# Graph edge attention, polynomial linear attention and expert routing over nodes

A Trainium2 kernel in raw Bass, and a series of changes to it. Each change is traced through the code, then its result is given.

The kernel projects 49 tiles of 128 nodes, sorts the 200000 edges by key, and then runs an edge phase of 440 steps arranged as 110 laps of four. In each step Pool gathers 512 table rows into `G`, DVE builds the one-hot block `OH`, PE forms row scores, DVE forms `eb`, ACT exponentiates it, DVE scales the gathered rows into `Gw`, PE sums them, and DVE adds the sum into `agg`. Most per-step buffers have two or four slots, and the row sums and row scores of a step share PSUM bank 1 or 2 by step parity. Feature products for a second attention are interleaved into the same laps, and a last phase runs normalisation, a router and eight experts. Each engine runs its own instruction stream, and hand-counted semaphores such as `z_done`, `w_done`, `gw_done`, `agg_made` and `agg_added` order the streams.

## The inputs

The reference program's inputs, by name, type and shape:

~~~text
x: float32 [6250, 256]
src: int32 [200000]
dst: int32 [200000]
L0_gnn_W: float32 [256, 256]
L0_gnn_attn_fc: float32 [4, 128]
L0_gnn_ln_gamma: float32 [256]
L0_gnn_ln_beta: float32 [256]
L0_gnn_ffn_w: float32 [256, 256]
L0_gnn_ffn_b: float32 [256]
L0_mix_Wqkv: float32 [768, 256]
L0_mix_bqkv: float32 [768]
L0_mix_Wproj: float32 [256, 256]
L0_mix_bproj: float32 [256]
L0_mix_temperature: float32 [1, 8, 1, 1]
L0_ffn_gamma: float32 [256]
L0_ffn_beta: float32 [256]
L0_ffn_Wr: float32 [256, 8]
L0_ffn_br: float32 [8]
L0_ffn_W1: float32 [8, 256, 512]
L0_ffn_b1: float32 [8, 512]
L0_ffn_W2: float32 [8, 512, 256]
L0_ffn_b2: float32 [8, 256]
~~~

## The kernel

This version passes the check below. Parts that the changes do not touch are left out, as marked.

~~~python
import math
from contextlib import ExitStack
import numpy as np
import concourse.bass as bass
from concourse import mybir
F32 = mybir.dt.float32
I32 = mybir.dt.int32
BF16 = mybir.dt.bfloat16
ALU = mybir.AluOpType
ACT = mybir.ActivationFunctionType
AX = mybir.AxisListType
P = 128
N = 6250
C = 256
E = 200000
NT = -(-N // P)
NP = NT * P
LAST = N - (NT - 1) * P
GH, GD = 4, 64
TW = C + GH
MH, MD = 8, 32
V1 = MD + 1
XD = MD + MD // 2
PAIRS = MH // 2
KVW = 2 * XD + 2 * V1
MAIN = MD // 2 * MD
TAIL = MD // 2 + MD + 1
FCH = MAIN // P
HEAD2 = 64
XE, HID = 8, 512
GT = 7
NG = NT // GT
TOK = GT * P
SEQ = 11
KEYS = 1 << SEQ
LEVELS = SEQ + 7
ROWBITS = 13
KEYTOP = 0x08000000
PADKEY = KEYTOP | ((1 << ROWBITS) - 1) << ROWBITS
EP = 125
EF = E // EP
U = 4
GE = U * P
NGR = -(-E // GE)
STEPS = -(-(NGR + NT - 1) // 4) * 4
LAPS = STEPS // 4
AGT = STEPS - NGR + 1
PLAN = 512
BIG = float(2.0 ** 100)
ROOM = 30800
SWAP1, SWAP2 = 32, 38
LATE = 5
LN_EPS = 1e-5
SCALE = float(MD) ** 0.25
# ... lines 55 to 57 left out
class At:
    def __init__(self, lap, slot, per):
        self.lap, self.slot, self.per = lap, slot, per
    @property
    def n(self):
        return self.lap * self.per + self.slot
    def __add__(self, d):
        s = self.slot + d
        return At(self.lap + s // self.per, s % self.per, self.per)
    def fixed(self):
        return isinstance(self.lap, int)
    def inside(self, end):
        return not self.fixed() or self.n < end
    def after(self, n):
        return not self.fixed() or self.n >= n
class Order:
    def __init__(self, engine, sem, idle=None):
        self.engine, self.sem, self.idle, self.count = engine, sem, idle, 0
    def mark(self, instruction):
        instruction.then_inc(self.sem, 1)
        self.count = self.count + 1
    def settle(self, alone=True):
        self.engine.wait_ge(self.sem, self.count)
        if self.idle is not None and alone:
            self.engine.sem_inc(self.idle, 1)
    def then(self, instruction, alone=True):
        self.mark(instruction)
        self.settle(alone)
    def laps(self, lap, base, per):
        self.count = base + lap * per
def build(nc, t):
    ctx = ExitStack()
    with ctx:
        _build(nc, t, ctx)
def _build(nc, t, ctx):
    def sb(name, shape, dt=F32):
        return ctx.enter_context(nc.sbuf_tensor(name, shape, dt))
    def sem(name):
        return ctx.enter_context(nc.semaphore(name))
    def over(ap, pattern, offset=0):
        return bass.AP(ap.tensor, ap.offset + offset, [list(ap.ap[0])] + [list(x) for x in pattern])
    table = nc.dram_tensor("table", [NP, TW], F32).ap()
    q_dram = nc.dram_tensor("q_dram", [NP, MH * XD], F32).ap()
    kv_dram = nc.dram_tensor("kv_dram", [NP, PAIRS, KVW], F32).ap()
    mix_dram = nc.dram_tensor("mix_dram", [NP, C], F32).ap()
    sorted_dram = nc.dram_tensor("sorted_dram", [P * KEYS // GE, GE], I32).ap()
    ident = sb("ident", [P, P])
    agg = sb("agg", [P, AGT, TW])
    sd_tab = sb("sd_tab", [P, NT, 2 * GH])
    row_tab = sb("row_tab", [P, NT, 2 * GH])
# ... lines 108 to 111 left out
    OHT = sb("OHT", [P, 4, U, P], BF16)
# ... lines 113 to 128 left out
    def carve(*shape, at=None):
# ... lines 130 to 139 left out
        elif len(shape) == 4:
            v = v.rearrange("p (a b c d) -> p a b c d", a=shape[0], b=shape[1], c=shape[2])
        return v
    key = [carve(KEYS), carve(KEYS)]
    flip = carve(8)
# ... lines 145 to 159 left out
    kvs = carve(2, PAIRS, KVW)
    whs = carve(2, TW)
    small = carve(2, 48)
    half = carve(2 * MH)
# ... lines 164 to 171 left out
    G = carve(4, U, TW)
    Gw = carve(2, U, TW)
    OH = carve(4, U, P)
    eb = carve(2, 3, U * GH)
    feat = carve(2, 2, MAIN)
    feat_tail = carve(2, 2, HEAD2)
# ... lines 178 to 220 left out
    pbank = [ctx.enter_context(nc.psum_tensor(f"bank{i}", [P, 512], F32)) for i in range(8)]
# ... lines 222 to 259 left out
    oht_copied = sem("oht_copied")
    s_made = sem("s_made")
    z_done = sem("z_done")
    w_done = sem("w_done")
    gw_done = sem("gw_done")
    agg_made = sem("agg_made")
    agg_added = sem("agg_added")
    unit_loaded = [sem(f"unit_loaded{i}") for i in range(4)]
    feat_done = sem("feat_done")
# ... lines 269 to 289 left out
    s_w4e = sem("s_w4e")
    g_loaded = sem("g_loaded")
    x4_loaded = sem("x4_loaded")
    var_ready = sem("var_ready")
    rstd_ready = sem("rstd_ready")
    tr_ready = sem("tr_ready")
    tr_made = sem("tr_made")
    tr_copied = sem("tr_copied")
    ff_made = sem("ff_made")
    ff_copied = sem("ff_copied")
    logt_made = sem("logt_made")
    log_copied = sem("log_copied")
    log_made = sem("log_made")
    rexp_ask = sem("rexp_ask")
    rexp_done = sem("rexp_done")
    eps_ask = sem("eps_ask")
    eps_done = sem("eps_done")
    h_made = sem("h_made")
    h_copied = sem("h_copied")
    ye_made = sem("ye_made")
    ye_done = sem("ye_done")
    out_ready = sem("out_ready")
    out_stored = sem("out_stored")
    out_last = sem("out_last")
    x4_ask = sem("x4_ask")
    kv_parts = sem("kv_parts")
    wfull_ready = sem("wfull_ready")
    wt_made = sem("wt_made")
    wt_copied = sem("wt_copied")
    b2_made = sem("b2_made")
    b2_done = sem("b2_done")
    KL = -(-NT // 4)
    LAPS_K = PAIRS * KL
    assert NT % 4 == 1 and LAPS_K + NT < LAPS - 1
    def alone(engine, s, value):
        engine.wait_ge(s, value)
        engine.sem_inc(idle, 1)
    def w_bank(k):
        return pbank[1 + k.slot % 2][:, 320:320 + U * GH].rearrange("p (u h) -> p u h", u=U)
    block = ctx.enter_context(nc.Block())
    @block.sync
    def _(sp):
        sp.wait_ge(s_vconst, 1)
        sp.dma_start(key[0][0:EP, 0:EF].bitcast(I32), t["src"].rearrange("(p f) -> p f", p=EP)).then_inc(s_edges_in, 16)
        sp.dma_start(key[1][0:EP, 0:EF].bitcast(I32), t["dst"].rearrange("(p f) -> p f", p=EP)).then_inc(s_edges_in, 16)
        def store_tile(a):
            rows = bass.ds(a.n * P, P)
            sp.wait_ge(proj_copied, a.n + 1)
            sp.dma_start(table[rows, :], whs[:, a.slot, :]).then_inc(st_out[a.slot], 16)
            sp.wait_ge(qkn_done, a.n + 1)
            sp.dma_start(q_dram[rows, :], qs[:, a.slot, :]).then_inc(st_out[a.slot], 16)
            sp.dma_start(kv_dram[rows, :, :], kvs[:, a.slot, :, :]).then_inc(st_out[a.slot], 16)
        def stores(first, end):
            with sp.Fori(first // 2, end // 2) as i:
                store_tile(At(i, 0, 2))
                store_tile(At(i, 1, 2))
        swaps = [0]
        def swap(bit):
            swaps[0] += 1
            sp.wait_ge(s_swap_ask, swaps[0])
            w = 32 << (bit - 5)
            for p0 in range(0, P, 2 * w):
                sp.dma_start(key[1][p0:p0 + w, :], key[0][p0 + w:p0 + 2 * w, :]).then_inc(s_swap, 16)
                sp.dma_start(key[1][p0 + w:p0 + 2 * w, :], key[0][p0:p0 + w, :]).then_inc(s_swap, 16)
        store_tile(At(0, 0, 2))
        store_tile(At(0, 1, 2))
        stores(2, SWAP1)
        swap(5)
        stores(SWAP1, SWAP2)
        swap(6)
        swap(5)
        stores(SWAP2, NT - 1)
        store_tile(At(NT // 2, 0, 2))
        sp.wait_ge(s_sorted, 1)
        sp.dma_start(sorted_dram.rearrange("(p g) e -> p (g e)", p=P), key[0][:, :].bitcast(I32)).then_inc(s_sorted_out, 16)
        sp.wait_ge(s_sorted_out, 16)
# ... lines 366 to 370 left out
        def load_k(pair, j, s):
            if isinstance(j, int) and j == 0:
                if pair:
                    sp.wait_ge(kv_parts, NT * pair)
            else:
                sp.wait_ge(kv_parts, NT * pair + 4 * j + s - 3)
            sp.dma_start(unit_in[:, s, :], kv_dram[bass.ds((4 * j + s) * P, P), pair, :]).then_inc(unit_loaded[s], 16)
        def load_q(q, s):
            if isinstance(q, int) and q == 0:
                sp.wait_ge(kv_parts, NT * PAIRS)
            else:
                sp.wait_ge(feat_done, 3 * (NT * PAIRS + 4 * q + s - 3))
            sp.dma_start(unit_in[:, s, 0:2 * XD], q_dram[bass.ds(q * P, P), s * 2 * XD:(s + 1) * 2 * XD]).then_inc(unit_loaded[s], 16)
        def store_mix(q):
            sp.wait_ge(mix_copied, q + 1)
            sp.dma_start(mix_dram[bass.ds(q * P, P), :], mixo[:, :]).then_inc(mix_stored, 16)
# ... lines 387 to 435 left out
        def store_out(a):
            sp.wait_ge(out_ready, a.n + 1)
            sp.dma_start(t["out"][bass.ds(a.n * TOK, TOK), :].rearrange("(a p) n -> p a n", p=P), ga[a.slot][:, :, :]).then_inc(out_stored, 16)
# ... lines 439 to 449 left out
    def _(pool):
# ... lines 451 to 492 left out
        for h in range(GH):
            for part, col in ((1, h), (0, GH + h)):
                pool.dma_start(a_blk[GD * (h % 2):GD * (h % 2) + GD, h // 2, col:col + 1],
                               t["attn_fc"][h, part * GD:(part + 1) * GD].rearrange("(n a) -> n a", a=1), allow_slow_non_contiguous=True).then_inc(s_w, 16)
                n += 1
        pool.wait_ge(s_w, 16 * n)
        o.then(pool.tensor_scalar(fac[:, 0:MH], fac[:, 0:MH], SCALE * SCALE, None, ALU.mult))
        o.then(pool.memset(fac[:, MH:2 * MH], SCALE))
        def normalise_x(a):
            s = a.slot
            v = small[:, s, :]
            alone(pool, stats_done, a.n + 1)
            o.then(pool.tensor_scalar(v[:, 2:3], v[:, 1:2], 1.0 / C, LN_EPS, ALU.mult, ALU.add), alone=False)
            o.then(pool.tensor_tensor(v[:, 3:4], v[:, 2:3], half[:, 0:1], ALU.pow))
            if a.after(2):
                alone(pool, xt_made, a.n - 1)
            pool.tensor_scalar(xn[:, s, :], xb[:, s, :], v[:, 0:1], v[:, 3:4], ALU.add, ALU.mult).then_inc(xn_done, 1)
        def normalise_qk(a):
# ... lines 511 to 525 left out
            if a.after(2):
                pool.wait_ge(st_out[s], 48 * (a.lap))
            rb = r.unsqueeze(2).to_broadcast([P, 2 * MH, MD])
            q2 = qs[:, s, :].rearrange("p (h d) -> p h d", d=XD)
            k2 = over(kvs[:, s, 0, :], [[KVW, PAIRS], [XD, 2], [1, MD]])
# ... lines 531 to 541 left out
        def tile1(a):
            if a.inside(NT - 2):
                normalise_x(a + 2)
            normalise_qk(a)
        PER = 15
# ... lines 547 to 568 left out
        def take_index(k):
            if k.after(4):
                alone(pool, gathered[k.slot], 16 * U * k.lap)
            pool.tensor_copy(ixbuf[:, k.slot, :].bitcast(I32), col_step[:, bass.ds(k.n, 1), :].rearrange("p a u -> p (a u)")).then_inc(idx_ready, 1)
        def gather(k):
            if (k + 1).inside(STEPS):
                take_index(k + 1)
            if k.after(4):
                pool.wait_ge(gw_done, k.n - 3)
            alone(pool, idx_ready, k.n + 1)
            for u in range(U):
                pool.indirect_dma_start(G[:, k.slot, u, :], None, table,
                                        bass.IndirectOffsetOnAxis(ap=ixbuf[:, k.slot, u:u + 1].bitcast(I32), axis=0)
                                        ).then_inc(gathered[k.slot], 16)
# ... lines 583 to 598 left out
    def _(act):
# ... lines 600 to 602 left out
        def load_x(a):
            if a.after(2):
                act.wait_ge(xn_done, a.n - 1)
            if a.fixed() and a.n == NT - 1:
                act.dma_start(xb[0:LAST, a.slot, :], t["x"][(NT - 1) * P:N, :]).then_inc(x_loaded[a.slot], 16)
            else:
                act.dma_start(xb[:, a.slot, :], t["x"][bass.ds(a.n * P, P), :]).then_inc(x_loaded[a.slot], 16)
        def stats(a):
            s = a.slot
            act.wait_ge(x_loaded[s], 16 * (a.lap + 1))
            if a.after(2):
                act.wait_ge(xn_done, a.n - 1)
            o.then(act.activation(junk[:, 0, :], xb[:, s, :], ACT.Copy, scale=-1.0 / C, accum_out=small[:, s, 0:1]))
            act.activation(junk[:, 1, :], xb[:, s, :], ACT.Square, bias=small[:, s, 0:1],
                           accum_out=small[:, s, 1:2]).then_inc(stats_done, 1)
            act.wait_ge(stats_done, a.n + 1)
        def copy_xt(a):
            s = a.slot
            act.wait_ge(xt_made, a.n + 1)
            if a.after(2):
                act.wait_ge(proj_made, a.n - 1)
            act.activation(xnT[:, s, :, :].rearrange("p c n -> p (c n)"), pbank[0 + s][:, 0:2 * P], ACT.Copy).then_inc(xt_copied, 1)
        def copy_proj(a):
# ... lines 626 to 632 left out
            o.mark(act.activation(kvs[:, s, :, 2 * XD:KVW], pbank[4 + s][:, 0:MH * V1].rearrange("p (a e) -> p a e", a=PAIRS), ACT.Copy))
            o.mark(act.activation(whs[:, s, :], pbank[6 + s][:, 0:TW], ACT.Copy))
            o.mark(act.activation(sd_tab[:, bass.ds(a.n, 1), :].rearrange("p a n -> p (a n)"), pbank[6 + s][:, C:WIDTH1], ACT.Copy))
            o.settle()
            act.sem_inc(proj_copied, 1)
        def tile1(a):
            if a.inside(NT - 3):
                load_x(a + 3)
            if a.inside(NT - 2):
                stats(a + 2)
            if a.inside(NT - 1):
                copy_xt(a + 1)
            copy_proj(a)
        PER = 6
        act.wait_ge(s_const, 2)
        load_x(At(0, 0, 2))
        load_x(At(0, 1, 2))
        stats(At(0, 0, 2))
        stats(At(0, 1, 2))
        load_x(At(1, 0, 2))
        copy_xt(At(0, 0, 2))
        tile1(At(0, 0, 2))
        tile1(At(0, 1, 2))
        base = o.count
        with act.Fori(1, NT // 2 - 2) as i:
            o.laps(i - 1, base, 2 * PER)
            tile1(At(i, 0, 2))
            tile1(At(i, 1, 2))
        o.count = base + 2 * PER * (NT // 2 - 3)
        for n in range(NT - 5, NT):
            tile1(At(n // 2, n % 2, 2))
        act.wait_ge(s_plan, 1)
        act.wait_ge(s_rowtab, 1)
        def copy_oht(k):
            s = k.slot
            if k.after(4):
                act.wait_ge(s_made, k.n - 3)
            i = act.value_load(istep[0:1, bass.ds(k.n, 1)], min_val=0, max_val=AGT - 1)
            o.mark(act.activation(rowt[:, s, :], row_pl[:, bass.ds(i, 1), :, :].rearrange("p a b n -> p (a b n)"), ACT.Copy))
            act.wait_ge(oht_made, k.n + 1)
            o.mark(act.activation(OHT[:, s, :, :].rearrange("p u n -> p (u n)"), pbank[0][:, :], ACT.Copy))
            o.settle()
            act.sem_inc(oht_copied, 1)
        def exps(k):
            act.wait_ge(z_done, k.n + 1)
            if k.after(2):
                act.wait_ge(agg_added, k.n - 1)
            e = eb[:, k.slot % 2, 2, :].rearrange("p (u h) -> p u h", u=U)
            act.activation(w_bank(k), e, ACT.Exp).then_inc(w_done, 1)
            act.activation(Gw[:, k.slot % 2, :, C:TW], e, ACT.Exp).then_inc(w_done, 1)
        def lap(i, mode="", q=None):
            for s in range(4):
                k = At(i, s, 4)
                if (k + 2).inside(STEPS):
                    copy_oht(k + 2)
                if mode == "q" and s == 0 and not (isinstance(q, int) and q == 0):
                    copy_yst(q - 1)
                if (k + 1).inside(STEPS):
                    exps(k + 1)
                if mode == "q":
                    q_part(q, s)
        def copy_yt():
            act.activation(yT[:, :, :].rearrange("p c n -> p (c n)"), pbank[6][:, 0:2 * P], ACT.Copy).then_inc(yt_copied, 1)
        def copy_yst(q):
            act.wait_ge(y_made, 4 * q + 4)
            for p0 in (0, 64):
                o.mark(act.activation(ysT[p0:p0 + V1, :], pbank[7][p0:p0 + V1, :], ACT.Copy))
            o.settle()
            act.sem_inc(yst_copied, 1)
        def copy_mix(q):
            act.wait_ge(mix_made, q + 1)
            if not isinstance(q, int) or q > 0:
                act.wait_ge(mix_stored, 16 * q)
            act.activation(mixo[:, :], pbank[6][:, 0:C], ACT.Copy).then_inc(mix_copied, 1)
        def q_part(q, s):
            first = isinstance(q, int) and q == 0
            for j in range(3):
                n = 12 * q + 3 * s + j
                act.wait_ge(ft_made, n + 1)
                if j == 0 and (not first or s >= 2):
                    act.wait_ge(y_made, 4 * q + s - 1)
                lo, w = 4 * j, min(4, 2 * FCH + 1 - 4 * j)
                act.activation(featT[:, s % 2, lo:lo + w, :].rearrange("p c n -> p (c n)"),
                               pbank[3 + j][:, 0:w * P], ACT.Copy).then_inc(ft_copied, 1)
            if not first and s == 2:
                act.wait_ge(yt_made, q)
                copy_yt()
            if not first and s == 3:
                copy_mix(q - 1)
        copy_oht(At(0, 0, 4))
        copy_oht(At(0, 1, 4))
        exps(At(0, 0, 4))
        PER = 8
        for pair in range(PAIRS):
            l0 = pair * KL
            lap(l0)
            base = o.count
            with act.Fori(l0 + 1, l0 + KL - 1) as i:
                o.laps(i - (l0 + 1), base, PER)
                lap(i)
            o.count = base + PER * (KL - 2)
            lap(l0 + KL - 1)
            act.wait_ge(kv_parts, NT * (pair + 1))
            if pair:
                act.wait_ge(kvc_made, 2 * pair)
            o.mark(act.activation(kvT[:, 0:512], pbank[5][:, :], ACT.Copy))
            for p0 in (MAIN, MAIN + HEAD2):
                o.mark(act.activation(kvT[:, p0:p0 + HEAD2], pbank[6][:, 0:HEAD2], ACT.Copy))
            o.settle()
            act.sem_inc(kvt_copied, 1)
        lap(LAPS_K, "q", 0)
        base = o.count
        with act.Fori(LAPS_K + 1, LAPS_K + NT) as i:
            o.laps(i - (LAPS_K + 1), base, PER + 2)
            lap(i, "q", i - LAPS_K)
        o.count = base + (PER + 2) * (NT - 1)
        copy_yst(NT - 1)
        act.wait_ge(yt_made, NT)
        copy_yt()
        copy_mix(NT - 1)
        base = o.count
        with act.Fori(LAPS_K + NT, LAPS - 1) as i:
            o.laps(i - (LAPS_K + NT), base, PER)
            lap(i)
        o.count = base + PER * (LAPS - 1 - LAPS_K - NT)
        lap(LAPS - 1)
        act.wait_ge(w_done, 2 * STEPS)
        act.sem_inc(s_act3_end, 1)
        act.wait_ge(s_w4, 16 * S4_LOADS)
        def copy_transposed(a, ph):
            for j in range(4):
                act.wait_ge(tr_made, (2 * a.n + ph) * 4 + j + 1)
                for c in range(2):
                    w = min(2, GT - 2 * j)
                    o.mark(act.activation(xT[a.slot][:, c, 2 * j * P:(2 * j + w) * P], pbank[j % 2][:, c * 2 * P:(c * 2 + w) * P], ACT.Copy))
                o.settle()
                act.sem_inc(tr_copied, 1)
        def prepare(a, part):
            if part == 0:
                act.wait_ge(eps_ask, a.n + 1)
                act.activation(den[:, :, :], den[:, :, :], ACT.Exp).then_inc(eps_done, 1)
            if part == 2:
                copy_transposed(a, 0)
            if part == 5:
                copy_transposed(a, 1)
        def copy_logits(a):
            act.wait_ge(logt_made, a.n + 1)
            flat = wT[0:XE, :, :].rearrange("p a n -> p (a n)")
            for hf in range(2):
                o.mark(act.activation(flat[:, hf * (TOK // 2):(hf + 1) * (TOK // 2)], pbank[hf][0:XE, 0:TOK // 2], ACT.Identity, bias=br[0:XE, 0:1]))
            o.settle()
            act.sem_inc(log_copied, 1)
        def exp_router(a):
            act.wait_ge(rexp_ask, a.n + 1)
            act.activation(rt[:, 7, :, 0], rt[:, 7, :, 0], ACT.Exp).then_inc(rexp_done, 1)
        def experts(a, ahead=True):
            for e in range(XE):
                if ahead:
                    prepare(a + 1, e)
                for c in range(4):
                    for hf in range(2):
                        n = (a.n * XE + e) * 8 + 2 * c + hf
                        act.wait_ge(h_made, n + 1)
                        if c == 0 and hf == 0 and (e or a.after(1)):
# ... lines 797 to 817 left out
    def _(dve):
# ... lines 819 to 856 left out
        def swap32():
            nonlocal cur
            o.then(dve.transpose(key[1 - cur][:, :], key[cur][:, :]))
            cur = 1 - cur
# ... lines 861 to 941 left out
        o.mark(dve.tensor_copy(row_tab[:, :, 0:GH], sd_tab[:, :, GH:2 * GH]))
        o.then(dve.tensor_tensor(sh, sd_tab[:, :, GH:2 * GH], dmax[:].unsqueeze(1).to_broadcast([P, NT, GH]), ALU.add))
        o.then(dve.scalar_tensor_tensor(sh, sh, 0.2, sh, ALU.mult, ALU.max))
        o.then(dve.memset(row_pl[:, :, :, :], 0.0))
# ... lines 946 to 958 left out
        o.mark(dve.memset(neg3[:, :, 0:GH], -BIG))
        o.mark(dve.memset(neg3[:, :, GH:2 * GH], 0.0))
        dve.wait_ge(qkn_done, NT)
        for i in range(2):
            dve.wait_ge(st_out[i], 48 * ((NT + 1 - i) // 2))
        o.then(dve.memset(coef[:, 0:1], 1.0 / N))
        o.mark(dve.memset(coef[0:MD, 0:1], 0.5 / N))
        h = MD // 2
        for p0 in (0, HEAD2):
            o.mark(dve.memset(coef[p0 + MD:p0 + HEAD2, 1:2], SCALE ** 4 / N))
            o.mark(dve.memset(coef[p0:p0 + MD, 1:2], SCALE ** 2 / N))
            o.settle()
            o.mark(dve.memset(coef[p0 + MD:p0 + MD + h, 1:2], SCALE ** 2 / N))
            o.mark(dve.memset(coef[p0:p0 + h, 1:2], 1.0 / N))
        o.then(dve.memset(feat_tail[:, :, :, :], 0.0))
        o.mark(dve.memset(feat_tail[:, :, :, TAIL - 1:TAIL], 1.0))
        o.mark(dve.memset(kv_tail[:, :, :], 0.0))
        o.mark(dve.memset(ysT[:, :], 0.0))
        o.mark(dve.memset(zmax[:], -3e38))
        o.mark(dve.memset(agg[:], 0.0))
        o.settle()
        dve.sem_inc(s_plan, 1)
        dve.sem_inc(s_rowtab, 1)
        def one_hot(k):
            s = k.slot
            if k.after(4):
                dve.wait_ge(agg_made, k.n - 3)
            dve.tensor_tensor(OH[:, s, :, :], iota_f[:].unsqueeze(1).to_broadcast([P, U, P]),
                              row_step[:, bass.ds(k.n, 1), :].rearrange("p a u -> p (a u)").unsqueeze(2).to_broadcast([P, U, P]),
                              ALU.is_equal).then_inc(oh_done, 1)
        def scores(k):
            s, h = k.slot, k.slot % 2
            ps = pbank[1 + h][:, 512 - 8 * U:512].rearrange("p (u n) -> p u n", u=U)
            z, lk, e = (eb[:, h, j, :].rearrange("p (u n) -> p u n", u=U) for j in range(3))
            dve.wait_ge(s_made, k.n + 1)
            dve.wait_ge(gathered[s], 16 * U * (k.lap + 1))
            if k.after(2):
                dve.wait_ge(w_done, 2 * (k.n - 1))
            o.then(dve.tensor_tensor(z, ps[:, :, 0:GH], G[:, s, :, C:TW], ALU.add))
            o.then(dve.scalar_tensor_tensor(lk, z, 0.2, z, ALU.mult, ALU.max))
            o.mark(dve.tensor_tensor(zmax[:], zmax[:], lk, ALU.max))
            dve.tensor_tensor(e, lk, ps[:, :, GH:2 * GH], ALU.subtract).then_inc(z_done, 1)
        def weigh(k):
            s, h = k.slot, k.slot % 2
            dve.wait_ge(w_done, 2 * (k.n + 1))
            over_h = w_bank(k).unsqueeze(3).to_broadcast([P, U, GH, GD])
            dve.tensor_tensor(Gw[:, h, :, 0:C].rearrange("p u (h d) -> p u h d", h=GH),
                              G[:, s, :, 0:C].rearrange("p u (h d) -> p u h d", h=GH), over_h, ALU.mult).then_inc(gw_done, 1)
        def row_tile(k):
            return dve.value_load(istep[0:1, bass.ds(k.n, 1)], min_val=0, max_val=AGT - 1)
        def add(k, i):
            dve.wait_ge(agg_made, k.n + 1)
            if (k + 2).inside(STEPS):
                dve.wait_ge(s_made, k.n + 3)
            if k.after(1):
                alone(dve, agg_added, k.n)
            row = agg[:, bass.ds(i, 1), :].rearrange("p a n -> p (a n)")
            dve.tensor_tensor(row, row, pbank[1 + k.slot % 2][:, 0:TW], ALU.add).then_inc(agg_added, 1)
        def features(unit, s, loads, used):
            dve.wait_ge(unit_loaded[s], 16 * loads)
            used()
            f, ft = feat[:, s % 2, :, :], feat_tail[:, s % 2, :, :]
            x = unit_in[:, s, :]
            h = MD // 2
            dve.tensor_tensor(f.rearrange("p h (d i) -> p h d i", i=MD), over(x, [[XD, 2], [0, h], [1, MD]]),
                              over(x, [[XD, 2], [1, h], [1, MD]]), ALU.mult).then_inc(feat_done, 1)
            dve.tensor_tensor(ft[:, :, 0:h], over(x, [[XD, 2], [1, h]]), over(x, [[XD, 2], [1, h]], h), ALU.mult).then_inc(feat_done, 1)
            dve.tensor_copy(ft[:, :, h:h + MD], over(x, [[XD, 2], [1, MD]])).then_inc(feat_done, 1)
        def k_features(pair, j, s):
            def used():
                if isinstance(j, int) and j == 0 and s < 2:
                    if pair:
                        dve.wait_ge(kv_parts, NT * pair)
                else:
                    dve.wait_ge(kv_parts, NT * pair + 4 * j + s - 1)
            per_pair = KL if s == 0 else KL - 1
            features(NT * pair + 4 * j + s, s, per_pair * pair + j + 1, used)
        def q_features(q, s):
            def used():
                if isinstance(q, int) and q == 0 and s < 2:
                    dve.wait_ge(kv_parts, NT * PAIRS)
                else:
                    dve.wait_ge(ft_made, 3 * (4 * q + s - 1))
            per_pair = KL if s == 0 else KL - 1
            features(NT * PAIRS + 4 * q + s, s, per_pair * PAIRS + q + 1, used)
        def normalise_y(q):
            dve.wait_ge(untr_made, q + 1)
            y3 = over(pbank[6][:, :], [[64, MH], [1, V1]])
            o.then(dve.reciprocal(yrec[:, :], y3[:, :, 0]))
            if not isinstance(q, int) or q > 0:
                dve.wait_ge(yt_made, q)
            o.then(dve.tensor_tensor(ysb[:, :].rearrange("p (h d) -> p h d", h=MH), y3[:, :, 1:V1],
                                     yrec[:, :].unsqueeze(2).to_broadcast([P, MH, MD]), ALU.mult))
            dve.sem_inc(y_done, 1)
        def lap(i, extra=None):
            for s in range(4):
                k = At(i, s, 4)
                weigh(k)
                if k.after(1):
                    tile = row_tile(k + -1)
                if extra is not None:
                    extra(s)
                if k.after(1):
                    add(k + -1, tile)
                if (k + 1).inside(STEPS):
                    scores(k + 1)
                if (k + 3).inside(STEPS):
                    one_hot(k + 3)
        def q_extra(q):
            def extra(s):
                q_features(q, s)
                if s == 1 and not (isinstance(q, int) and q == 0):
                    normalise_y(q - 1)
            return extra
        one_hot(At(0, 0, 4))
        one_hot(At(0, 1, 4))
        one_hot(At(0, 2, 4))
        scores(At(0, 0, 4))
        STEP = 3
        for pair in range(PAIRS):
            l0 = pair * KL
            lap(l0, lambda s: k_features(pair, 0, s))
            base = o.count
            per = 4 * STEP
            with dve.Fori(1, KL - 1) as j:
                o.laps(j - 1, base, per)
                lap(j + l0, lambda s: k_features(pair, j, s))
            o.count = base + per * (KL - 2)
            lap(l0 + KL - 1, lambda s: k_features(pair, KL - 1, s) if s == 0 else None)
            for half_ in range(2):
                dve.wait_ge(kvc_made, 2 * pair + half_ + 1)
                if half_ == 0:
                    for c in range(FCH):
                        src = over(pbank[7][:, :], [[HEAD2, 2], [1, V1]], c * P)
                        o.mark(dve.tensor_scalar(kvm[:, 2 * pair:2 * pair + 2, c, :], src, coef[:, 0:1] if c == 0 else 1.0 / N, None, ALU.mult))
                else:
                    for p0 in (0, HEAD2):
                        o.mark(dve.tensor_scalar(kv_tail[p0:p0 + TAIL, pair, p0:p0 + V1], pbank[7][p0:p0 + TAIL, p0:p0 + V1], coef[p0:p0 + TAIL, 1:2], None, ALU.mult))
                o.settle()
                dve.sem_inc(kvc_copied, 1)
        lap(LAPS_K, q_extra(0))
        base = o.count
        per = 4 * STEP + 2
# ... lines 1102 to 1113 left out
        add(At(LAPS - 1, 3, 4), row_tile(At(LAPS - 1, 3, 4)))
        dve.wait_ge(agg_added, STEPS)
        o.then(dve.tensor_reduce(dmax[:], zmax[:].rearrange("p u h -> p h u"), AX.X, ALU.max))
        dve.sem_inc(s_edges_end, 1)
        dve.wait_ge(s_w4, 16 * S4_LOADS)
        dve.wait_ge(s_mall, 2)
        def variance(src):
            for j in range(GT):
                o.mark(dve.bn_stats(st[:, j, :], src[:, j, :]))
            alone(dve, vord_s, o.count)
            for j in range(GT):
                o.mark(dve.bn_aggr(mv[:, j, :], st[:, j, :]))
            o.settle()
            o.then(dve.tensor_scalar(mv[:, :, 1], mv[:, :, 1], LN_EPS, None, ALU.add))
            dve.sem_inc(var_ready, 1)
        def norm(g, n, src, dst, gamma=None, beta=None):
            dve.wait_ge(rstd_ready, 3 * g + n + 1)
            for j in range(GT):
                o.mark(dve.tensor_scalar(dst[:, j, :], src[:, j, :], mv[:, j, 0:1], rs[:, j:j + 1], ALU.subtract, ALU.mult))
            o.settle()
            if gamma is not None:
                o.then(dve.tensor_tensor(dst, dst, gamma.unsqueeze(1).to_broadcast([P, GT, C]), ALU.mult))
                o.then(dve.tensor_tensor(dst, dst, beta.unsqueeze(1).to_broadcast([P, GT, C]), ALU.add))
        L, eq, r1, m1, r2, m2, tmp, w = (rt[:, j, :, :] for j in range(8))
        def top(values, mask, best):
            o.then(dve.tensor_reduce(best[:, :, 0], values, AX.X, ALU.max))
            o.then(dve.tensor_tensor(eq, values, best[:, :, 0:1].to_broadcast([P, GT, XE]), ALU.is_equal))
            o.then(dve.tensor_tensor(eq, eq, dsp[:, 32:40].unsqueeze(1).to_broadcast([P, GT, XE]), ALU.mult))
            o.then(dve.tensor_reduce(best[:, :, 1], eq, AX.X, ALU.max))
            o.then(dve.tensor_tensor(mask, eq, best[:, :, 1:2].to_broadcast([P, GT, XE]), ALU.is_equal))
        def prepare(a, part):
            g, x = a.n, ga[a.slot]
            tiles = bass.ds(g * GT, GT)
            if part == 0:
                o.then(dve.tensor_tensor(den[:, :, :], mxs[:].unsqueeze(1).to_broadcast([P, GT, GH]), row_tab[:, tiles, GH:2 * GH], ALU.subtract))
                dve.sem_inc(eps_ask, 1)
                dve.wait_ge(eps_done, g + 1)
                o.then(dve.tensor_scalar(den[:, :, :], den[:, :, :], 1e-15, None, ALU.mult))
                o.then(dve.tensor_tensor(den[:, :, :], den[:, :, :], agg[:, tiles, C:TW], ALU.add))
                o.then(dve.reciprocal(den[:, :, :], den[:, :, :]))
                if a.after(2):
                    dve.wait_ge(out_stored, 16 * (g - 1))
                for hh in range(GH):
                    o.mark(dve.tensor_tensor(x[:, :, hh * GD:(hh + 1) * GD], agg[:, tiles, hh * GD:(hh + 1) * GD],
                                             den[:, :, hh:hh + 1].to_broadcast([P, GT, GD]), ALU.mult))
                o.settle()
                dve.wait_ge(g_loaded, 32 * g + 16)
# ... lines 1161 to 1166 left out
            if part == 3:
# ... lines 1168 to 1175 left out
                if a.fixed() and g == 0:
                    dve.wait_ge(s_wb, 16)
                o.then(dve.tensor_tensor(gb[:, :, :], gb[:, :, :], b_proj.unsqueeze(1).to_broadcast([P, GT, C]), ALU.add))
                dve.wait_ge(g_loaded, 32 * g + 32)
                o.then(dve.tensor_tensor(gb[:, :, :], gb[:, :, :], gc[:, :, :], ALU.add))
# ... lines 1181 to 1203 left out
        def router_weights(a):
            dve.wait_ge(rexp_done, a.n + 1)
            o.then(dve.tensor_scalar(r1[:, :, 2], w[:, :, 0], 1.0, None, ALU.add))
            o.then(dve.reciprocal(r1[:, :, 3], r1[:, :, 2]))
            o.then(dve.tensor_tensor(r1[:, :, 4], r1[:, :, 3], w[:, :, 0], ALU.mult))
            o.mark(dve.tensor_tensor(m1, m1, r1[:, :, 3:4].to_broadcast([P, GT, XE]), ALU.mult))
            o.mark(dve.tensor_tensor(m2, m2, r1[:, :, 4:5].to_broadcast([P, GT, XE]), ALU.mult))
            o.settle()
            o.then(dve.tensor_tensor(wfull[a.slot], m1, m2, ALU.add))
            dve.sem_inc(wfull_ready, 1)
# ... lines 1214 to 1247 left out
    def _(pe):
# ... lines 1249 to 1255 left out
        def transpose_x(a):
            s = a.slot
            pe.wait_ge(xn_done, a.n + 1)
            if a.after(2):
                pe.wait_ge(xt_copied, a.n - 1)
            for c in range(2):
                ins = pe.transpose(pbank[s][:, c * P:(c + 1) * P], xn[:, s, c * P:(c + 1) * P], ident[:])
            ins.then_inc(xt_made, 1)
# ... lines 1264 to 1276 left out
        def tile1(a):
            if a.inside(NT - 1):
                transpose_x(a + 1)
            project(a)
# ... lines 1281 to 1306 left out
        def open_kv():
            for bnk, w in ((5, MAIN), (6, HEAD2)):
                z = zero_b[:].unsqueeze(1).to_broadcast([P, 4, P]) if w == MAIN else zero_b[:, 0:w]
                pe.matmul(pbank[bnk][:, 0:w], zero_b[:], z, start=True, stop=False, skip_group_check=True)
        def transpose_oh(k):
            s = k.slot
            pe.wait_ge(oh_done, k.n + 1)
            if k.after(1):
                pe.wait_ge(oht_copied, k.n)
            for u in range(U):
                ins = pe.transpose(pbank[0][:, u * P:(u + 1) * P], OH[:, s, u, :], ident[:])
            ins.then_inc(oht_made, 1)
        def row_scores(k):
# ... lines 1320 to 1326 left out
            for u in range(U):
                for j in range(4):
                    ins = pe.matmul(out[:, u * w:(u + 1) * w], OHT[:, s, u, :], rowt[:, s, j * w:(j + 1) * w],
                                    start=False, stop=(j == 3), skip_group_check=True)
            ins.then_inc(s_made, 1)
        def sum_rows(k):
            s, h = k.slot, k.slot % 2
            pe.wait_ge(gw_done, k.n + 1)
            if k.after(2):
                pe.wait_ge(agg_added, k.n - 1)
            for u in range(U):
                ins = pe.matmul(pbank[1 + h][:, 0:TW], OH[:, s, u, :], Gw[:, h, u, :], start=(u == 0), stop=(u == U - 1))
            ins.then_inc(agg_made, 1)
        def kv_part(pair, j, s):
            pe.wait_ge(feat_done, 3 * (NT * pair + 4 * j + s + 1))
            for hh in range(2):
                v1 = unit_in[:, s, 2 * XD + hh * V1:2 * XD + (hh + 1) * V1]
                for bnk, f in ((5, feat[:, s % 2, hh, :]), (6, feat_tail[:, s % 2, hh, :])):
                    ins = pe.matmul(pbank[bnk][HEAD2 * hh:HEAD2 * hh + V1, 0:MAIN if bnk == 5 else HEAD2], v1, f,
                                    start=False, stop=False, skip_group_check=True)
            ins.then_inc(kv_parts, 1)
        def kv_turn(pair):
            pe.wait_ge(kvt_copied, pair + 1)
            if pair:
                pe.wait_ge(kvc_copied, 2 * pair)
            for c in range(4):
                ins = pe.transpose(pbank[7][:, c * P:(c + 1) * P], kvT[:, c * P:(c + 1) * P], ident[:])
            ins.then_inc(kvc_made, 1)
            pe.wait_ge(kvc_copied, 2 * pair + 1)
            pe.transpose(pbank[7][:, 0:P], kvT[:, MAIN:MAIN + 2 * HEAD2], ident[:]).then_inc(kvc_made, 1)
        def ft_part(q, s):
            first = isinstance(q, int) and q == 0
            pe.wait_ge(feat_done, 3 * (NT * PAIRS + 4 * q + s + 1))
            for j in range(3):
                n = 12 * q + 3 * s + j
                if not first or s > 0:
                    pe.wait_ge(ft_copied, n - 2)
                for x in range(4 if j < 2 else 1):
                    src = feat[:, s % 2, j, x * P:(x + 1) * P] if j < 2 else feat_tail[:, s % 2, :, :].rearrange("p h n -> p (h n)")
                    ins = pe.transpose(pbank[3 + j][:, x * P:(x + 1) * P], src, ident[:])
                ins.then_inc(ft_made, 1)
# ... lines 1368 to 1396 left out
        def lap(i, extra=None, middle=None):
            for s in range(4):
                k = At(i, s, 4)
                if (k + 2).inside(STEPS):
                    transpose_oh(k + 2)
                if middle is not None:
                    middle(s)
                sum_rows(k)
                if (k + 2).inside(STEPS):
                    row_scores(k + 2)
                if extra is not None:
                    extra(s)
        def q_extra(q):
            def extra(s):
                if s != 1 and not (isinstance(q, int) and q == 0):
                    tail_part(q - 1, max(s - 1, 0))
                y_part(q, s)
            return extra
        transpose_oh(At(0, 0, 4))
        transpose_oh(At(0, 1, 4))
# ... lines 1417 to 1436 left out
        lap(LAPS - 1)
        pe.wait_ge(agg_made, STEPS)
        pe.sem_inc(s_pe3_end, 1)
        pe.wait_ge(s_w4, 16 * S4_LOADS)
        pe.wait_ge(mix_copied, NT)
        pe.wait_ge(agg_added, STEPS)
        def transposes(a, ph):
            g = a.n
# ... lines 1445 to 1485 left out
        def router(a):
            pe.wait_ge(tr_copied, (2 * a.n + 2) * 4)
            for hf in range(2):
                for c in range(2):
                    ins = pe.matmul(pbank[hf][0:XE, 0:TOK // 2], wr[:, c, :], xT[a.slot][:, c, hf * (TOK // 2):(hf + 1) * (TOK // 2)],
                                    start=(c == 0), stop=(c == 1))
            ins.then_inc(logt_made, 1)
        def second_bias(a):
            pe.wait_ge(wt_copied, a.n + 1)
            pe.wait_ge(ff_copied, (a.n + 1) * GT)
            for j in range(GT):
                if j >= 2:
                    pe.wait_ge(b2_done, a.n * GT + j - 1)
                pe.matmul(pbank[2 + j % 2][:, 0:C], wT[0:XE, j, :], b2[0:XE, :], start=True, stop=True).then_inc(b2_made, 1)
# ... lines 1500 to 1539 left out
INPUTS = ("x", "src", "dst", "W", "WT", "attn_fc", "ln_gamma", "ln_beta", "ffn_w", "ffn_b", "WqkvT", "bqkv",
          "WprojT", "bproj", "temp", "gamma", "beta", "Wr", "br", "W1", "b1p", "W2", "b2")
def kernel(**inputs):
# ... lines 1543 to 1554 left out
    for name in INPUTS:
        a = _np.ascontiguousarray(laid[name])
        arrays["in_" + name] = a
        t[name] = nc.dram_tensor("in_" + name, a.shape, mybir.dt.from_np(a.dtype), kind="ExternalInput").ap()
    t["out"] = nc.dram_tensor("out", (N, C), F32, kind="ExternalOutput").ap()
    build(nc, t)
    r = _run(nc, [arrays], core_ids=[0])
    return r.results[0]["out"]
~~~

## The check

Each version is built for the chip and then run in the instruction-level simulator with its race detector on. The run must end, and the outputs must be finite and agree with the reference within bounds. A version can fail by a data race (a PSUM bank conflict among them), a semaphore race, a deadlock, NaN or inf, wrong values, a read of memory that it has not written, or a refusal by the build. The simulator fills memory that was never written with NaN and refuses most reads of bytes that still belong to an earlier tile.

## Change 1, to the kernel above

~~~diff
--- before.py
+++ after.py
@@ -1000,8 +1000,8 @@
             dve.tensor_tensor(e, lk, ps[:, :, GH:2 * GH], ALU.subtract).then_inc(z_done, 1)
         def weigh(k):
             s, h = k.slot, k.slot % 2
-            dve.wait_ge(w_done, 2 * (k.n + 1))
-            over_h = w_bank(k).unsqueeze(3).to_broadcast([P, U, GH, GD])
+            dve.wait_ge(w_done, k.n + 1)
+            over_h = Gw[:, h, :, C:TW].unsqueeze(3).to_broadcast([P, U, GH, GD])
             dve.tensor_tensor(Gw[:, h, :, 0:C].rearrange("p u (h d) -> p u h d", h=GH),
                               G[:, s, :, 0:C].rearrange("p u (h d) -> p u h d", h=GH), over_h, ALU.mult).then_inc(gw_done, 1)
         def row_tile(k):
~~~

The change makes `weigh` read its weights from `Gw[:, h, :, C:TW]` instead of the `w_bank(k)` columns of PSUM, and lowers its `w_done` wait from `2 * (k.n + 1)` to `k.n + 1`. Two things are to be checked: whether `w_done` at `k.n + 1` implies that the `Gw` activation of `exps(k)` has finished, and whether `sum_rows(k)` starts only after both activations of `exps(k)`.

`exps(k)` issues two activations, and each carries `.then_inc(w_done, 1)`. The first writes `w_bank(k)` and brings the count to 2k+1. The second writes `Gw[:, k.slot % 2, :, C:TW]` and brings it to 2k+2. The Trainium skill's PSUM page says that an increment attached to an engine instruction fires when that instruction completes. At step 0 `weigh(0)` waits for 1, which the `w_bank` activation alone supplies, and then reads columns 256 to 259 of `Gw` half 0 as `over_h`. The activation that writes those columns can still be running, and DVE has waited for nothing else that covers it.

`sum_rows(k)` reads all 260 columns and waits on `gw_done` and `agg_added`. `gw_done` stands for `weigh(k)`, which carries only the weak `w_done` wait, so at step 0 this read is unordered too. `weigh(0)` is met first, because `sum_rows(0)` waits for its `gw_done`. From step 1 on, k+1 is at most 2k, so `weigh(k)` can pass on earlier steps' increments alone. DVE reads weights that ACT is still writing.

Verdict: it fails with a data race.

Result: the version failed with a data race.

~~~text
RaceCondition: Single-core race (core 0)
READ(room) without proper synchronization with prior op WRITE(room) which is Activation instruction #448, but this READ is only synchronized with Activation instructions through #447.
Prior Instruction I-1679 : ACT Activation out=[dt.float32@room_set+4416:[[30800, 128], [260, 4], [1, 4]]] in=[dt.float32@room_set+8320:[[30800, 128], [1, 16]], 0, 1, 0] func=ActivationFunctionType.Exp  update:S[w_done]++1
Current Instruction I-6014 : DVE TensorTensor wait:S[w_done]>=1 out=[dt.float32@room_set+4160:[[30800, 128], [260, 4], [1, 256]]] in=[dt.float32@room_set:[[30800, 128], [260, 4], [1, 256]], dt.float32@room_set+4416:[[30800, 128], [260, 4], [1, 4], [0, 64]]] op=AluOpType.mult  update:S[gw_done]++1
~~~

## Change 2, to the kernel above

~~~diff
--- before.py
+++ after.py
@@ -993,7 +993,7 @@
             dve.wait_ge(s_made, k.n + 1)
             dve.wait_ge(gathered[s], 16 * U * (k.lap + 1))
             if k.after(2):
-                dve.wait_ge(w_done, 2 * (k.n - 1))
+                dve.wait_ge(w_done, k.n - 1)
             o.then(dve.tensor_tensor(z, ps[:, :, 0:GH], G[:, s, :, C:TW], ALU.add))
             o.then(dve.scalar_tensor_tensor(lk, z, 0.2, z, ALU.mult, ALU.max))
             o.mark(dve.tensor_tensor(zmax[:], zmax[:], lk, ALU.max))
~~~

The change lowers the `w_done` wait in `scores(k)` from `2 * (k.n - 1)` to `k.n - 1`, while `exps` still increments `w_done` twice per step. Two things are to be checked: whether both activations of `exps(k - 2)` have read `eb` before `scores(k)` overwrites that half, and whether ACT's `w_bank` write has finished before `scores(k)` reads the same PSUM bank.

`exps(k-2)` reads `eb` half k % 2 in both of its activations, and they bring `w_done` to 2(k-1). `scores(k)` overwrites that half. In the DVE `lap`, `scores(k + 1)` comes after `weigh(k)` in the same slot, so from step 1 on `scores(k)` follows `weigh(k-1)`. That call keeps `dve.wait_ge(w_done, 2 * (k.n + 1))`, which for step k-1 is a wait for 2k. At k = 2 the changed wait asks for 1, but `weigh(1)` has already waited for 4. At k = 439 it asks for 438, after `weigh(438)` waited for 878. The count 2k covers both activations of every step through k-1, including the two `eb` reads.

`scores(k)` reads columns 480 to 511 of bank 1 + k % 2. ACT's earlier `w_bank` write there belongs to step k-2, so the same count of 2k has it finished. ACT's next one belongs to `exps(k)`, which waits for `z_done` k+1, raised by the last instruction of `scores(k)` itself. The lowered wait is below a count that DVE has already passed.

Verdict: it passes the check.

Result: the version passed the check.

## Change 3, to the kernel above

~~~diff
--- before.py
+++ after.py
@@ -1008,8 +1008,6 @@
             return dve.value_load(istep[0:1, bass.ds(k.n, 1)], min_val=0, max_val=AGT - 1)
         def add(k, i):
             dve.wait_ge(agg_made, k.n + 1)
-            if (k + 2).inside(STEPS):
-                dve.wait_ge(s_made, k.n + 3)
             if k.after(1):
                 alone(dve, agg_added, k.n)
             row = agg[:, bass.ds(i, 1), :].rearrange("p a n -> p (a n)")
@@ -1058,10 +1056,10 @@
                     tile = row_tile(k + -1)
                 if extra is not None:
                     extra(s)
+                if (k + 1).inside(STEPS):
+                    scores(k + 1)
                 if k.after(1):
                     add(k + -1, tile)
-                if (k + 1).inside(STEPS):
-                    scores(k + 1)
                 if (k + 3).inside(STEPS):
                     one_hot(k + 3)
         def q_extra(q):
~~~

The change drops the `s_made` wait from `add` and, in the DVE `lap`, issues `scores(k + 1)` before `add(k + -1, tile)` instead of after it. Two things are to be checked: whether `row_scores(k + 1)` has finished writing its bank before `add(k + -1, tile)` reads that bank, and whether the waits among `scores`, `exps`, `add` and `sum_rows` form no cycle in the new order.

In slot k, `add(k + -1, tile)` reads columns 0 to 259 of the bank of step k-1. `row_scores(k + 1)` writes that bank, because the two steps have the same parity. `scores(k + 1)` waits for `s_made` k+2, the value that the deleted line, `k.n + 3` at step k-1, required. It now precedes `add` on the DVE stream, so `row_scores(k + 1)` has finished. PE returns to the bank with `sum_rows(k+1)`, which waits for `agg_added` k, and so does ACT's `exps(k+1)`. In slot 439 there is no `scores(440)`, but `(k + 2).inside(STEPS)` also keeps PE from issuing `row_scores(440)`.

`scores(k+1)` waits for `s_made` k+2, as `add(k-1)` did before the change, for `w_done` 2k, already met by `weigh(k)`, and for its gather, whose `gw_done` wait is k-2. It does not wait for `exps(k+1)`. `exps(k+1)` needs `add(k-1)`, which needs `agg_made` k from `sum_rows(k-1)`. That needs `gw_done` k from `weigh(k-1)` and `agg_added` k-2 from `add(k-3)`, both in earlier DVE slots. The chain runs backwards in steps and closes no circle.

Verdict: it passes the check.

Result: the version passed the check.
